# A change to a kernel

A Trainium2 kernel in raw Bass. Each change is traced through the code before it is run; then its result is given, and at the end why.

## The inputs

From the reference program:

~~~python
kernel_name = 'mk_seq_postln_d2_jaxref_r8_9fad40'
~~~

The reference program's inputs, by name, type and shape:

~~~text
L0_attn_x: float32 [32, 256, 128]
L0_attn_Wq: float32 [128, 128]
L0_attn_Wk: float32 [128, 128]
L0_attn_Wv: float32 [128, 128]
L0_attn_Wp: float32 [128, 128]
L0_attn_bp: float32 [128]
L0_attn_rel_embed: float32 [256, 128]
L0_ffn_router_w: float32 [128, 14]
L0_ffn_rms_w: float32 [14, 128]
L0_ffn_w1: float32 [14, 128, 256]
L0_ffn_w2: float32 [14, 256, 128]
L0_ffn_rms_w_s: float32 [2, 128]
L0_ffn_w1_s: float32 [2, 128, 256]
L0_ffn_w2_s: float32 [2, 256, 128]
L1_attn_ln1_g: float32 [128]
L1_attn_ln1_b: float32 [128]
L1_attn_Wk: float32 [128, 128]
L1_attn_Wv: float32 [128, 128]
L1_attn_Wr: float32 [128, 128]
L1_attn_Wo: float32 [128, 128]
L1_attn_time_decay: float32 [128]
L1_attn_time_first: float32 [128]
L1_attn_mix_k: float32 [128]
L1_attn_mix_v: float32 [128]
L1_attn_mix_r: float32 [128]
L1_attn_ln2_g: float32 [128]
L1_attn_ln2_b: float32 [128]
L1_attn_Wfk: float32 [128, 512]
L1_attn_Wfv: float32 [512, 128]
L1_attn_Wfr: float32 [128, 128]
L1_ffn_ln1_w: float32 [128]
L1_ffn_ln1_b: float32 [128]
L1_ffn_in_proj_w: float32 [384, 128]
L1_ffn_in_proj_b: float32 [384]
L1_ffn_out_proj_w: float32 [128, 128]
L1_ffn_out_proj_b: float32 [128]
L1_ffn_ln2_w: float32 [128]
L1_ffn_ln2_b: float32 [128]
L1_ffn_router_w: float32 [8, 128]
L1_ffn_w1: float32 [8, 128, 256]
L1_ffn_w2: float32 [8, 256, 128]
~~~

## The kernel

This version passes the check below. Parts that the changes do not touch are left out, as marked.

~~~python
from contextlib import ExitStack
import concourse.bass as bass
from concourse import mybir
ALU = mybir.AluOpType
ACT = mybir.ActivationFunctionType
AX = mybir.AxisListType
F32 = mybir.dt.float32
BF16 = mybir.dt.bfloat16
I32 = mybir.dt.int32
P = 128
B, T, D = 32, 256, 128
TOK = B * T
BLK = T // P
NPG = P // B
NT = TOK // P
# ... lines 16 to 24 left out
def scope(nc, ctx, tag):
    def sb(name, shape, dt=F32):
        return ctx.enter_context(nc.sbuf_tensor(f"{tag}_{name}", shape, dt))
    def psum(name):
        return ctx.enter_context(nc.psum_tensor(f"{tag}_{name}", [P, 512], F32))
# ... lines 30 to 49 left out
class Core:
    def __init__(self, nc, ctx, a):
# ... lines 52 to 60 left out
        self.x3 = dr("x3", [B, T, D])
        self.zeros = sb("zeros", [P, D])
        self.vector_passed, self.pool_passed, self.sync_passed = (
            ctx.enter_context(nc.semaphore(x)) for x in ("vector_passed", "pool_passed", "sync_passed"))
# ... lines 65 to 106 left out
def project_heads(nc, c, heads):
# ... lines 108 to 110 left out
    with ExitStack() as ctx:
        sb, psum, sem = scope(nc, ctx, "project")
# ... lines 113 to 199 left out
def attend_relative(nc, c, heads_in):
# ... lines 201 to 206 left out
    order = [0, 1, "out0", "out1", 2, 3, 4, 5, 6, 7, 8, 9, "out2", "out3", 10, 11, 12, 13, "heads", "project", 14, 15]
    late = {0: "out0", 4: "out2", 6: "heads"}
    early = {1: "out1", 5: "out3", 7: "project"}
    extras = ("out0", "out1", "out2", "out3", "heads", "project")
    MV = 32
    with ExitStack() as ctx:
# ... lines 213 to 296 left out
        def _(pe):
# ... lines 298 to 339 left out
            def turn(t, h):
                bank_free(t, h)
                n = NH * t + h - LAG
                pe.wait_ge(first_centred, n + 1)
                pe.wait_ge(centred, n + 1)
                bank = bank_of(h)
                for j in range(3):
                    mm = nc.tensor.transpose(bank[:, j * P:(j + 1) * P], score[:, (h - LAG) % RING, j * P:(j + 1) * P], c.ident[:, :])
                mm.then_inc(turned, 1)
            def extra(t, what):
# ... lines 350 to 356 left out
                elif what == "project":
# ... lines 358 to 390 left out
            def batch(t):
                v = t % 3
                first, last = t == 0, t == B
                for s in range(STEPS):
# ... lines 395 to 405 left out
                    if not (first and h < LAG) and not (last and h >= LAG):
                        turn(t, h)
                        turn(t, h + 1)
# ... lines 409 to 463 left out
        def _(dve):
# ... lines 465 to 494 left out
            def extra(t, what):
# ... lines 496 to 498 left out
                elif what == "project":
# ... lines 500 to 506 left out
            def statistics(t):
                dve.wait_ge(drained, extra_no(t + 1, "project"))
# ... lines 509 to 555 left out
        def _(pool):
# ... lines 557 to 571 left out
            def add_bias(t):
                pool.wait_ge(x_in, 16 * t + 16)
                if t > 0:
                    pool.wait_ge(drained, extra_no(t, "project"))
# ... lines 576 to 606 left out
GRP = 4
# ... lines 608 to 720 left out
def score_tokens(nc, c, ex, logit, std, shared):
    a, n = c.a, ex.n
    with ExitStack() as ctx:
# ... lines 724 to 734 left out
        groups = NT // GRP
# ... lines 736 to 744 left out
        def _(pe):
# ... lines 746 to 750 left out
            def turn(g):
                pe.wait_ge(z_ready, g + 1)
                wait_past(pe, zt_done, g - 1)
                for j in range(GRP):
                    mm = nc.tensor.transpose(turn_bank[g % 2][:, j * P:(j + 1) * P], ex.z[:, GRP * g + j, :], c.ident[:, :])
                mm.then_inc(turned, 1)
# ... lines 757 to 763 left out
            turn(0)
            for g in range(groups):
                if g + 1 < groups:
                    turn(g + 1)
                score(g)
        @block.scalar
        def _(act):
            for g in range(groups):
# ... lines 772 to 775 left out
        def _(dve):
# ... lines 777 to 803 left out
            for g in range(groups):
                if g + 2 < groups:
# ... lines 806 to 969 left out
def route(nc, c, ex, shared, func, hidden_bias, extra, out):
# ... lines 971 to 975 left out
    with ExitStack() as ctx:
# ... lines 977 to 1030 left out
        def _(sp):
# ... lines 1032 to 1049 left out
            view = out.rearrange("s (g n) d -> n s g d", n=NPG)
            for k in range(B // batches):
                sp.wait_ge(kept, batches * (k + 1))
                for n in range(NPG):
                    sp.dma_start(view[n][:, k * chunk:(k + 1) * chunk, :],
                                 c.rows[n * B:(n + 1) * B, k * chunk:(k + 1) * chunk, :]).then_inc(stored, 16)
            sp.wait_ge(stored, 16 * NPG * B // batches)
        @block.tensor
        def _(pe):
            def shared_experts(group):
# ... lines 1060 to 1073 left out
                def output(t):
                    wait_past(pe, acc_out, t - 1)
                    pe.wait_ge(s_ready, 4 * t + 4)
                    for j in range(BLK):
                        for k in range(4):
                            mm = nc.tensor.matmul(s_acc[t % 2][:, j * D:(j + 1) * D], s_hid[t % 2][:, k, j * P:(j + 1) * P],
                                                  w2s[:, k, :], start=k == 0, stop=k == 3)
                    mm.then_inc(acc_done, 1)
                turn_z(first)
                for t in range(first, last):
# ... lines 1084 to 1086 left out
                    if t > first:
                        output(t - 1)
                output(last - 1)
            def turn(s):
                if s % CH == 0:
                    q = s // CH
                    pe.wait_ge(rows_in[q % 3], 16 * (q // 3 + 1))
                wait_past(pe, rows_ready, s - 1)
                nc.tensor.transpose(turn_bank[s % 2][:, 0:P], rows_sb[:, s // CH % 3, s % CH, :], c.ident[:, :]
                                    ).then_inc(turned, 1)
# ... lines 1097 to 1105 left out
            def output(s, e):
                u = s % 2
                pe.wait_ge(hid_ready, s + 1)
                wait_past(pe, y_ready, s - 1)
                for k in range(2):
                    w = flat(ex.w2[:, bass.ds(e, 1), k * D:(k + 1) * D])
                    mm = nc.tensor.matmul(y_bank[u][:, 0:D], hid[u][:, k, :], w, start=k == 0, stop=k == 1)
                mm.then_inc(y_made, 1)
# ... lines 1114 to 1117 left out
            turn(0)
            turn(1)
            hidden(0)
            for s in range(STEPS):
                if s % CH == 0:
                    experts = experts_of(mybir.EngineType.PE, s)
                if s + 2 < STEPS:
                    turn(s + 2)
                if s + 1 < STEPS:
                    hidden(s + 1)
                output(s, experts[s % CH])
# ... lines 1129 to 1212 left out
        def _(dve):
# ... lines 1214 to 1217 left out
            def output(s):
                q = s // CH
                dve.wait_ge(y_made, s + 1)
                if q >= 2 and s % CH == 0:
                    dve.wait_ge(rows_out[q % 2], 16 * (q // 2))
                nc.vector.tensor_copy(y[:, q % 2, s % CH, :], y_bank[s % 2][:, 0:D]).then_inc(y_ready, 1)
# ... lines 1224 to 1275 left out
                s.then_inc(folded, 1)
                for t in range(BPG):
                    add_shared(t)
            due = lambda t: min(S + (t + LEAD) * S // BPG, STEPS)
            for s in range(due(0)):
                output(s)
            for t in range(B):
                steps = range(due(t), due(t + 1))
                if shared and t >= BPG:
                    add_shared(t)
                    dve.wait_ge(acc_out, t + 1)
                first_sum(t)
                for s in steps[0:2]:
                    output(s)
                second_sum(t)
                for s in steps[2:3]:
                    output(s)
                statistics(t)
                for s in steps[3:4]:
                    output(s)
                aggregate(t)
                for s in steps[4:]:
                    output(s)
                if t >= BEHIND:
                    keep(t - BEHIND)
            for t in range(B - BEHIND, B):
                keep(t)
def load_columns(sp, a, names, dst, done):
    for k, name in enumerate(names):
        sp.dma_start(dst[:, k:k + 1], a[name]).then_inc(done, 16)
def recur(nc, c, groups):
    a = c.a
    NK = 4 * D // P
    names = ("mix_k", "mix_v", "mix_r", "rwkv_ln1_g", "rwkv_ln1_b", "time_decay", "time_first", "rwkv_ln2_g", "rwkv_ln2_b")
    AHEAD, DEEP, SUMS = 1, 4, 8
    with ExitStack() as ctx:
        sb, psum, sem = scope(nc, ctx, "recur")
        raw, w_now, w_old = (sb(x, [P, 3, D]) for x in ("w_raw", "w_now", "w_old"))
        w_out, w_r = sb("w_out", [P, D]), sb("w_r", [P, D])
        w_k, w_v = sb("w_k", [P, NK * P]), sb("w_v", [P, NK, D])
        cols, rest = sb("cols", [P, len(names)]), sb("rest", [P, 3])
        decay, keep, decay_row = sb("decay", [P, 1]), sb("keep", [P, 1]), sb("decay_row", [P, T])
        wkv_eps = sb("wkv_eps", [P, 1])
        z, z2 = ([sb(f"{x}{u}", [P, BLK, D]) for u in range(2)] for x in ("z", "z2"))
        xn, yn = ([sb(f"{x}{u}", [P, 1 + T]) for u in range(2)] for x in ("xn", "yn"))
        e_k, half_tanh, gated, both = ([sb(f"{x}{u}", [P, T]) for u in range(2)] for x in ("e_k", "half_tanh", "gated", "both"))
        ekv, scan_a, scan_b, b_eps, b_inv, ratio = (sb(x, [P, T]) for x in ("ekv", "scan_a", "scan_b", "b_eps", "b_inv", "ratio"))
        relu, kk = sb("relu", [P, NK, T]), [sb(f"kk{u}", [P, NK, T]) for u in range(2)]
        half_tanh2, gated2 = sb("half_tanh2", [P, T]), sb("gated2", [P, T])
        x1, fresh = ([sb(f"{x}{u}", [P, BLK, D]) for u in range(DEEP)] for x in ("x1_", "fresh"))
        total = [sb(f"total{u}", [P, BLK, D]) for u in range(SUMS)]
        stats = [sb(f"stats{k}", [P, BLK, 6]) for k in range(3)]
        moments, scales = ([[sb(f"{x}{k}_{u}", [P, BLK, 2]) for u in range(2)] for k in range(3)] for x in ("moments", "scales"))
        shifted, minus = ([sb(f"{x}{k}", [P, BLK]) for k in range(3)] for x in ("shifted", "minus"))
        turn_bank, turn2_bank, gate_bank, out_bank = (psum(x) for x in ("turn_bank", "turn2_bank", "gate_bank", "out_bank"))
        kv_bank, key_bank = ([psum(f"{x}{u}") for u in range(2)] for x in ("kv_bank", "key_bank"))
        loaded, decayed, folded, zero_set = sem("loaded"), sem("decayed"), sem("folded"), sem("zero_set")
        z_ready, turned, xn_ready, made, exped, tanhed, o_made = (
            sem(x) for x in ("z_ready", "turned", "xn_ready", "made", "exped", "tanhed", "o_made"))
        ekv_done, a_scanned, b_scanned, eps_added, inverted, ratio_done, gated_done, x1_done, doubled = (
            sem(x) for x in ("ekv_done", "a_scanned", "b_scanned", "eps_added", "inverted", "ratio_done", "gated_done", "x1_done",
                             "doubled"))
        z2_ready, turned2, yn_ready, both_ready, r2_made, k_made, rectified, squared, tanhed2, v_made, gated2_done, totalled, kept = (
            sem(x) for x in ("z2_ready", "turned2", "yn_ready", "both_ready", "r2_made", "k_made", "rectified", "squared", "tanhed2",
                             "v_made", "gated2_done", "totalled", "kept"))
        stats_done, moments_done, shift_done, root_done, scale_done = (
            [sem(f"{x}{k}") for k in range(3)] for x in ("stats_done", "moments_done", "shift_done", "root_done", "scale_done"))
        stored, regrouped = [sem(f"stored{u}") for u in range(DEEP)], sem("regrouped")
        block = ctx.enter_context(nc.Block())
        loads = 16 * (7 + len(names))
        live = lambda t: 0 <= t < B
        turns = range(-AHEAD, B + 8)
        @block.sync
        def _(sp):
            for k, name in enumerate(("rwkv_wk", "rwkv_wv", "rwkv_wr")):
                sp.dma_start(raw[:, k, :], a[name]).then_inc(loaded, 16)
            load_columns(sp, a, names, cols, loaded)
            sp.dma_start(w_out[:, :], a["rwkv_wo"]).then_inc(loaded, 16)
            sp.dma_start(w_k[:, :], a["rwkv_wfk"]).then_inc(loaded, 16)
            sp.dma_start(w_v[:, :, :], a["rwkv_wfv"].rearrange("(k p) d -> p k d", p=P)).then_inc(loaded, 16)
            sp.dma_start(w_r[:, :], a["rwkv_wfr"]).then_inc(loaded, 16)
            def regroup(t):
                sp.wait_ge(stored[t % DEEP], 16 * (t // DEEP + 1))
                for n in range(NPG):
                    sp.dma_start(groups[n * B + t:n * B + t + 1, :, :], c.x3[t:t + 1].rearrange("o (g n) d -> n o g d", n=NPG)[n]
                                 ).then_inc(regrouped, 16)
            for t in range(B):
                sp.wait_ge(kept, t + 1)
                sp.dma_start(c.x3[t].rearrange("(j p) d -> p j d", p=P), fresh[t % DEEP][:, :, :]).then_inc(stored[t % DEEP], 16)
                if t:
                    regroup(t - 1)
            regroup(B - 1)
            sp.wait_ge(regrouped, 16 * NPG * B)
        @block.tensor
        def _(pe):
            pe.wait_ge(folded, 4)
            def turn(t):
                pe.wait_ge(z_ready, t + 1)
                wait_past(pe, xn_ready, t)
                for j in range(BLK):
                    mm = nc.tensor.transpose(turn_bank[:, j * P:(j + 1) * P], z[t % 2][:, j, :], c.ident[:, :])
                mm.then_inc(turned, 1)
            def project(t):
                u = t % 2
                pe.wait_ge(xn_ready, t + 1)
                wait_past(pe, exped, t - 1)
                wait_past(pe, ekv_done, t - 1)
                for k, out in enumerate((kv_bank[u][:, 0:T], kv_bank[u][:, T:2 * T], gate_bank[:, 0:T])):
                    if k == 2:
                        wait_past(pe, tanhed, t)
                        wait_past(pe, tanhed2, t - 3)
                    nc.tensor.matmul(out, w_now[:, k, :], xn[u][:, 1:], start=True, stop=False)
                    nc.tensor.matmul(out, w_old[:, k, :], xn[u][:, 0:T], start=False, stop=True).then_inc(made, 1)
            def output(t):
                u = t % 2
                pe.wait_ge(gated_done, t + 1)
                wait_past(pe, x1_done, t)
                wait_past(pe, gated2_done, t - 3)
                for j in range(BLK):
                    mm = nc.tensor.matmul(out_bank[:, j * D:(j + 1) * D], gated[u][:, j * P:(j + 1) * P],
                                          w_out[:, :], start=True, stop=True)
                mm.then_inc(o_made, 1)
            def turn_second(t):
                pe.wait_ge(z2_ready, t + 1)
                wait_past(pe, yn_ready, t)
                for j in range(BLK):
                    mm = nc.tensor.transpose(turn2_bank[:, j * P:(j + 1) * P], z2[t % 2][:, j, :], c.ident[:, :])
                mm.then_inc(turned2, 1)
            def keys(t):
                pe.wait_ge(both_ready, t + 1)
                for k in range(NK):
                    if k % 2 == 0:
                        wait_past(pe, rectified, 2 * (t - 1) + k // 2 + 1)
                    mm = nc.tensor.matmul(key_bank[k // 2][:, k % 2 * T:(k % 2 + 1) * T], w_k[:, k * P:(k + 1) * P], both[t % 2][:, :],
                                          start=True, stop=True)
                    if k % 2:
                        mm.then_inc(k_made, 1)
            def receptance(t):
                pe.wait_ge(yn_ready, t + 1)
                wait_past(pe, tanhed2, t)
                pe.wait_ge(tanhed, min(t + 4, B))
                for j in range(BLK):
                    mm = nc.tensor.matmul(gate_bank[:, T + j * D:T + (j + 1) * D], yn[t % 2][:, 1 + j * P:1 + (j + 1) * P], w_r[:, :],
                                          start=True, stop=True)
                mm.then_inc(r2_made, 1)
            def values(t):
                pe.wait_ge(squared, t + 1)
                wait_past(pe, gated2_done, t)
                pe.wait_ge(x1_done, min(t + 4, B))
                for j in range(BLK):
                    for k in range(NK):
                        mm = nc.tensor.matmul(out_bank[:, T + j * D:T + (j + 1) * D], kk[t % 2][:, k, j * P:(j + 1) * P], w_v[:, k, :],
                                              start=k == 0, stop=k == NK - 1)
                mm.then_inc(v_made, 1)
            for i in turns:
                if live(i - 4):
                    keys(i - 4)
                if live(i - 1):
                    project(i - 1)
                if live(i - 2):
                    output(i - 2)
                if live(i):
                    turn(i)
                if live(i - 3):
                    turn_second(i - 3)
                if live(i - 5):
                    values(i - 5)
                if live(i - 4):
                    receptance(i - 4)
        @block.scalar
        def _(act):
            act.wait_ge(loaded, loads)
            act.wait_ge(zero_set, 1)
            nc.scalar.activation(decay[:, :], cols[:, 5:6], ACT.Exp).then_inc(decayed, 1)
            act.wait_ge(decayed, 1)
            nc.scalar.activation(keep[:, :], decay[:, :], ACT.Exp, scale=-1.0).then_inc(decayed, 1)
            def normalise(src, out, scale, done):
                for j in range(BLK):
                    e = nc.scalar.activation(out[:, j, :], src[:, j, :], ACT.Identity, bias=scale[:, j, 1:2], scale=scale[:, j, 0:1])
                e.then_inc(done, 1)
            def exponents(t):
                u = t % 2
                act.wait_ge(made, 3 * t + 2)
                wait_past(act, b_scanned, t - 1)
                nc.scalar.activation(e_k[u][:, 0:1], kv_bank[u][:, 0:1], ACT.Exp, bias=cols[:, 6:7])
                nc.scalar.activation(e_k[u][:, 1:], kv_bank[u][:, 1:T], ACT.Exp).then_inc(exped, 1)
            def normalise_first(t):
                act.wait_ge(scale_done[0], t + 1)
                wait_past(act, turned, t - 1)
                normalise(c.rows[:, BLK * t:BLK * (t + 1), :], z[t % 2], scales[0][t % 2], z_ready)
            def normalise_second(t):
                act.wait_ge(scale_done[1], t + 1)
                wait_past(act, turned2, t - 1)
                normalise(x1[t % DEEP], z2[t % 2], scales[1][t % 2], z2_ready)
            def rectify(t):
                for b in range(2):
                    act.wait_ge(k_made, 2 * t + b + 1)
                    wait_past(act, squared, t)
                    nc.scalar.activation(relu[:, 2 * b:2 * b + 2, :].rearrange("p k t -> p (k t)"), key_bank[b][:, :], ACT.Relu
                                         ).then_inc(rectified, 1)
            def affine_second(t):
                act.wait_ge(turned2, t + 1)
                wait_past(act, both_ready, t - 1)
                wait_past(act, r2_made, t - 1)
                nc.scalar.activation(yn[t % 2][:, 1:], turn2_bank[:, 0:T], ACT.Identity, bias=cols[:, 8:9], scale=cols[:, 7:8]
                                     ).then_inc(yn_ready, 1)
            def add_eps(t):
                act.wait_ge(b_scanned, t + 1)
                wait_past(act, inverted, t)
                nc.scalar.activation(b_eps[:, :], scan_b[:, :], ACT.Identity, bias=wkv_eps[:, 0:1]).then_inc(eps_added, 1)
            def gate(t):
                act.wait_ge(made, 3 * t + 3)
                wait_past(act, gated_done, t - 1)
                nc.scalar.activation(half_tanh[t % 2][:, :], gate_bank[:, 0:T], ACT.Tanh, scale=0.5).then_inc(tanhed, 1)
            def square(t):
                act.wait_ge(rectified, 2 * t + 2)
                wait_past(act, v_made, t - 1)
                nc.scalar.activation(kk[t % 2][:, :, :], relu[:, :, :], ACT.Square).then_inc(squared, 1)
            def affine(t):
                act.wait_ge(turned, t + 1)
                wait_past(act, made, 3 * t - 3)
                nc.scalar.activation(xn[t % 2][:, 1:], turn_bank[:, 0:T], ACT.Identity, bias=cols[:, 4:5], scale=cols[:, 3:4]
                                     ).then_inc(xn_ready, 1)
            def normalise_third(t):
                act.wait_ge(scale_done[2], t + 1)
                if t >= DEEP:
                    act.wait_ge(stored[t % DEEP], 16 * (t // DEEP))
                normalise(total[t % SUMS], fresh[t % DEEP], scales[2][t % 2], kept)
            def gate_second(t):
                act.wait_ge(r2_made, t + 1)
                wait_past(act, gated2_done, t)
                nc.scalar.activation(half_tanh2[:, :], gate_bank[:, T:2 * T], ACT.Tanh, scale=0.5).then_inc(tanhed2, 1)
            for i in turns:
                if live(i - 1):
                    exponents(i - 1)
                if live(i - 3):
                    normalise_second(i - 3)
                if live(i):
                    normalise_first(i)
                if live(i - 4):
                    rectify(i - 4)
                if live(i - 3):
                    affine_second(i - 3)
                if live(i - 1):
                    add_eps(i - 1)
                    gate(i - 1)
                if live(i - 4):
                    square(i - 4)
                if live(i):
                    affine(i)
                if live(i - 7):
                    normalise_third(i - 7)
                if live(i - 4):
                    gate_second(i - 4)
        @block.vector
        def _(dve):
# ... lines 1532 to 1609 left out
            for i in turns:
                ahead = i + AHEAD
                if live(ahead) and ahead >= 2:
                    spread(0, ahead, c.rows[:, BLK * ahead:BLK * (ahead + 1), :])
                if live(i - 6):
                    aggregate(2, i - 6)
                if live(i - 1):
                    weigh(i - 1)
                if live(ahead) and ahead >= 2:
                    aggregate(0, ahead)
                if live(i - 1):
                    scan_weights(i - 1)
                if live(i - 2):
                    add_output(i - 2)
                if live(i - 1):
                    scan_values(i - 1)
                if live(i - 2):
                    dve.wait_ge(x1_done, i - 1)
                    spread(1, i - 2, x1[(i - 2) % DEEP])
                if live(i - 1):
                    invert(i - 1)
                if live(i - 2):
                    aggregate(1, i - 2)
                if live(i - 5):
                    gate_second(i - 5)
                if live(i - 1):
                    divide(i - 1)
                if live(i - 5):
                    add_second(i - 5)
                if live(i - 1):
                    gate(i - 1)
                if live(i - 5):
# ... lines 1642 to 1644 left out
        def _(pool):
# ... lines 1646 to 1665 left out
            for i in turns:
                if live(i + AHEAD):
                    scale(0, i + AHEAD)
                if live(i - 3):
                    add_old(i - 3)
                if live(i - 2):
                    scale(1, i - 2)
                    double(i - 2)
                if live(i - 6):
                    scale(2, i - 6)
def attend_batches(nc, c, groups, mean, rstd):
# ... lines 1677 to 1682 left out
    with ExitStack() as ctx:
# ... lines 1684 to 1691 left out
        causal_f, causal = sb("causal_f", [P, NPG * P]), sb("causal", [P, NPG * P], BF16)
# ... lines 1693 to 1696 left out
        q_blocks, k_blocks, hn_blocks = ([sb(f"{x}{v}", [P, SLOTS * NPG, HB, B]) for v in range(2)]
                                         for x in ("q_blocks", "k_blocks", "hn_blocks"))
        v_blocks = [sb(f"v_blocks{s}", [P, NPG, D]) for s in range(SLOTS)]
        centred, e_x, prob = ([sb(f"{x}{u}", [P, NPG * HB, B]) for u in range(2)] for x in ("centred", "e_x", "prob"))
        peak, total = sb("peak", [P, NPG * HB]), sb("total", [P, NPG * HB])
        recip = [sb(f"recip_{u}", [P, NPG * HB]) for u in range(2)]
        prob_t, out_t = sb("prob_t", [P, NPG * P]), sb("out_t", [P, HB, NPG, B])
# ... lines 1704 to 1725 left out
        def _(pool):
# ... lines 1727 to 1751 left out
            for b in range(HB):
                s = nc.gpsimd.affine_select(out=causal_f[b * B:(b + 1) * B, :], in_=causal_f[b * B:(b + 1) * B, :],
                                            compare_op=ALU.is_ge, fill=-BIG, base=0, pattern=[[0, NPG * HB], [-1, B]],
# ... lines 1755 to 1760 left out
            def spread(f, v):
# ... lines 1762 to 1764 left out
                rows = hn[v][:, :].rearrange("p (n s) -> p n s", s=B).unsqueeze(2).broadcast_to([P, SLOTS * NPG, HB, B])
# ... lines 1766 to 1783 left out
        def _(pe):
# ... lines 1785 to 1788 left out
            def turn(f):
                pe.wait_ge(z_ready, f + 1)
                for s in range(SLOTS):
                    mm = nc.tensor.transpose(positions(turn_bank, s), z[:, s, :], c.ident[:, :])
                mm.then_inc(turned, 1)
            def project(f, v):
                pe.wait_ge(hn_ready, f + 1)
                pe.wait_ge(q_ready, f)
                nc.tensor.matmul(q_bank[:, :], w_in[:, 0:D], hn[v][:, :], start=True, stop=True).then_inc(q_made, 1)
                pe.wait_ge(k_ready, f)
                nc.tensor.matmul(k_bank[:, :], w_in[:, D:2 * D], hn[v][:, :], start=True, stop=True).then_inc(k_made, 1)
            def scores(g, s, v):
                pe.wait_ge(softened, soft.before(g))
                nc.tensor.matmul(s_bank[:, :], ident_bf[:, :], causal[:, :], start=True, stop=False)
                for n in range(NPG):
                    q, k = (x[v][:, s * NPG + n, :, :].rearrange("p h s -> p (h s)") for x in (q_blocks, k_blocks))
                    mm = nc.tensor.matmul(s_bank[:, n * P:(n + 1) * P], q, k, start=False, stop=n == NPG - 1)
                mm.then_inc(s_made, 1)
            def value(g, s, v):
                pe.wait_ge(v_ready, g)
                for n in range(NPG):
                    rows = hn_blocks[v][:, s * NPG + n, :, :].rearrange("p h s -> p (h s)")
# ... lines 1811 to 1813 left out
            def turn_probs(g, u):
# ... lines 1815 to 1817 left out
                for n in range(NPG):
                    mm = nc.tensor.transpose(p_bank[:, n * P:(n + 1) * P], flat_p[:, n * P:(n + 1) * P], c.ident[:, :])
                mm.then_inc(p_turned, 1)
            def mix(g, s):
                pe.wait_ge(p_out, g + 1)
                pe.wait_ge(o_out, g)
                for n in range(NPG):
# ... lines 1825 to 1827 left out
            def output(g):
                pe.wait_ge(o_out, g + 1)
                pe.wait_ge(x_out, g)
                for b in range(HB):
                    mm = nc.tensor.matmul(x_bank[:, 0:D], out_t[:, b, :, :].rearrange("p n s -> p (n s)"), w_out_b[:, b, :],
                                          start=b == 0, stop=b == HB - 1)
                mm.then_inc(x_made, 1)
            def step(f, v, first=False, last=False):
                for s in range(SLOTS):
# ... lines 1837 to 1846 left out
                    if not last:
                        if s == 1:
                            turn(f + 1)
                        if s == 2:
                            project(f + 1, 1 - v)
                    if back:
                        mix(g - 2, (s - 2) % SLOTS)
                    if not first or s >= 3:
                        output(g - 3)
            turn(0)
            project(0, 0)
# ... lines 1858 to 1862 left out
            for s in range(2):
                turn_probs(NT - 2 + s, s)
                mix(NT - 2 + s, SLOTS - 2 + s)
                output(NT - 3 + s)
            output(NT - 1)
        @block.scalar
        def _(act):
# ... lines 1870 to 1888 left out
            def outputs_out(g):
                act.wait_ge(o_made, g + 1)
                act.wait_ge(x_made, g)
                nc.scalar.copy(out_t[:, :, :, :], o_bank[:, :].rearrange("p (n h s) -> p h n s", n=NPG, h=HB)
# ... lines 1893 to 1919 left out
        def _(dve):
# ... lines 1921 to 1932 left out
            def prepare(f):
                for s in range(SLOTS):
                    at = SLOTS * f + s
                    m = nc.vector.tensor_scalar(z[:, s, :], groups[:, at, :], mean[:, at:at + 1], rstd[:, at:at + 1],
# ... lines 1937 to 1955 left out
            def place_values(g, s):
                dve.wait_ge(v_made, g + 1)
                nc.vector.tensor_tensor(v_blocks[s][:, :, :], v_bank[:, :].rearrange("p (n d) -> p n d", d=D),
                                        along(column_a[:, :, :].rearrange("p h d -> p (h d)"), NPG), ALU.mult
                                        ).then_inc(v_ready, 1)
            def add(g):
# ... lines 1962 to 1965 left out
                nc.vector.tensor_tensor(c.rows[:, g, :], groups[:, g, :], fresh[:, :], ALU.add).then_inc(rows_done, 1)
# ... lines 1967 to 1991 left out
def build(nc, a, out):
    with ExitStack() as ctx:
# ... lines 1994 to 2004 left out
        groups = ctx.enter_context(nc.sbuf_tensor("groups", [P, NT, D], F32))
        recur(nc, c, groups)
        with nc.sbuf_tensor("attend1_mean", [P, NT], F32) as mean, nc.sbuf_tensor("attend1_rstd", [P, NT], F32) as rstd:
            row_stats(nc, c, "attend1", groups, mean[:, :], rstd[:, :], LN_EPS)
            attend_batches(nc, c, groups, mean, rstd)
        with ExitStack() as second:
# ... lines 2011 to 2013 left out
            route(nc, c, ex, False, ACT.Gelu, True, groups, out)
# ... lines 2015 to 2049 left out
~~~

## The check

Each version is built for the chip and then run in the instruction-level simulator with its race detector on. The run must end, and the outputs must be finite and agree with the reference within bounds. A version can fail by a data race, a semaphore race, a deadlock, NaN or inf, wrong values, a read of memory that it has not written, or a refusal by the build. The simulator fills memory that was never written with NaN and refuses most reads of bytes that still belong to an earlier tile.

## Change 1, to the kernel above

~~~diff
--- before.py
+++ after.py
@@ -1428,20 +1428,19 @@
                                               start=k == 0, stop=k == NK - 1)
                 mm.then_inc(v_made, 1)
             for i in turns:
-                if live(i - 4):
-                    keys(i - 4)
-                if live(i - 1):
-                    project(i - 1)
-                if live(i - 2):
-                    output(i - 2)
-                if live(i):
-                    turn(i)
-                if live(i - 3):
-                    turn_second(i - 3)
                 if live(i - 5):
                     values(i - 5)
                 if live(i - 4):
                     receptance(i - 4)
+                    keys(i - 4)
+                if live(i - 3):
+                    turn_second(i - 3)
+                if live(i - 2):
+                    output(i - 2)
+                if live(i - 1):
+                    project(i - 1)
+                if live(i):
+                    turn(i)
         @block.scalar
         def _(act):
             act.wait_ge(loaded, loads)
~~~

### Trace

1. The diff has one hunk, in the tensor engine's main loop of `recur`.
 - Old order in trip i: `keys(i-4)`, `project(i-1)`, `output(i-2)`, `turn(i)`, `turn_second(i-3)`, `values(i-5)`, `receptance(i-4)`.
 - New order: `values(i-5)`, `receptance(i-4)`, `keys(i-4)`, `turn_second(i-3)`, `output(i-2)`, `project(i-1)`, `turn(i)`.
 - Function bodies, banks (`kv_bank`, `gate_bank`, `out_bank`, `key_bank`, the turn banks), shapes and indices are unchanged. Each moved call carries its waits: `z2_ready`, `gated_done`, `xn_ready`, `x1_done`, `tanhed`, `yn_ready`, `squared`, `both_ready`. The scalar, vector and pool loops are unchanged.

2. `values(i-5)` now comes first. It waits `pe.wait_ge(x1_done, min(t + 4, B))`; for trip 5, t=0, the bound is 4. Does an earlier call feed it? `x1_done` is named for the output stage; by name and by `add_output(i - 2)`, entry 4 belongs to t=3, whose `o_made` comes from `output(3)`. In trip 5 that call now lies after `values(0)`. The body of `add_output` is left out, so this is a likely block at trip 5, not a proven one.

3. `receptance(i-4)` waits `pe.wait_ge(tanhed, min(t + 4, B))`. In trip 4, t=0, the bound is 4. On the scalar engine `gate(t)` does `act.wait_ge(made, 3 * t + 3)` and ends `.then_inc(tanhed, 1)`, so the fourth increment is `gate(3)`, needing `made` >= 12. Each `project` gives three increments, so trips 1 to 3 reach 9 at most; 12 needs `project(3)`, which now sits later in the tensor engine's trip 4. Receptance waits for a call queued behind it: a cycle at trip 4. In the old order `project(3)` preceded it. `wait_past` is not needed for this.

4. `keys(i-4)` after `receptance` waits `both_ready`, with `wait_past(pe, rectified, ...)`. It writes `key_bank`, which the other two do not touch. Trip 4 is already blocked above it.

5. `turn_second(i-3)` is now ahead of `project(i-1)`. In trip 3, `turn_second(0)` does `pe.wait_ge(z2_ready, t + 1)`, so `z2_ready` >= 1. Who raises it, and when? Only `normalise_second(0)` on the scalar engine, in its trip 3. That loop's trip 3 begins with `exponents(i - 1)`, that is `exponents(2)`, before `normalise_second(0)`. `exponents(2)` does `act.wait_ge(made, 3 * t + 2)`, so `made` >= 8. After `project(0)` and `project(1)`, `made` is 6. Values 7 and 8 come from `project(2)`, in the tensor engine's trip 3, now queued behind `turn_second(0)`.
 The cycle is: `turn_second(0)` waits for `normalise_second(0)`, which is behind `exponents(2)`, which waits for `project(2)`, which is behind `turn_second(0)`. Each wait stands in its engine's instruction stream, so nothing behind it starts. Step 3's cycle is therefore not the first.

6. Is anything earlier blocked? Trip 0: only `turn(0)` runs, waiting `z_ready` 1 from `normalise_first(0)` in scalar trip 0. Trip 1: `project(0)` waits `xn_ready` 1, from `affine(0)` in scalar trip 0, fed by `turn(0)`; `turn(1)` follows, fed by `normalise_first(1)` after `exponents(0)`, which needs `made` 2 from `project(0)`. No cycle.
 Trip 2: `output(0)` waits `gated_done` 1. The vector loop calls `gate(0)` in its trip 1, after `weigh(0)` and the scans; scalar trip 1 supplies `exponents(0)`, `add_eps(0)` and `gate(0)`, needing `made` 3. None of the printed calls needs `project(1)`. The vector bodies are left out, but a block there would also be a hang. Then `project(1)` brings `made` to 6 and `turn(2)` follows.

7. Does the reordering also open a race before trip 3? `output(0)` writes `out_bank` columns 0:256 and `project` writes `kv_bank` and `gate_bank`; tensor writes stay in one queue. `project(1)` still waits `wait_past(pe, tanhed, t)` before `gate_bank`. Readers keep their waits on `made` and `o_made`. No guard was removed, so no race is shown before the stop.

8. Weighing: the trip 3 cycle through `z2_ready` and `made` follows from printed lines and holds on every schedule, because the moved order on the tensor engine and the fixed order on the scalar engine are each program order within that engine's queue. The `tanhed` cycle at trip 4 and the probable `x1_done` one at trip 5 come later. The forecast is a hang with the tensor engine stopped in `turn_second(0)` and the scalar engine in `exponents(2)`.

Verdict before the run: it deadlocks (chance of passing: 2 in 100).

### Result

The version deadlocked.

~~~text
DeadlockException: Deadlock detected!
simulate(): machine quiescent with 9 timeline(s) still parked — deadlock:
  Core 0: ACT waits for PE, PE waits for ACT.
  The program has branches, so an instruction said to be still to come may never run.
  Core 0: ACT is stuck at I-30765 (EventSemaphore, just before kernel.py:1459): recur_made (Sem229) is 6 and must be >= 8. PE I-29281 (Matmult, kernel.py:1388) would add 1, but comes 7 instructions after I-29271, where PE is stuck; 89 more instructions would add to it.
  Core 0: PE is stuck at I-29271 (Matmult, kernel.py:1402): recur_z2_ready (Sem242) is 0 and must be >= 1. ACT I-30770 (Activation, kernel.py:1453) would add 1, but comes 4 instructions after I-30765, where ACT is stuck; 31 more instructions would add to it.
  Core 0: DVE is stuck at I-32113 (EventSemaphore, just before kernel.py:1550): recur_exped (Sem230) is 2 and must be >= 3. ACT I-30767 (Activation, kernel.py:1460) would add 1, but comes 2 instructions after I-30765, where ACT is stuck; 29 more instructions would add to it.
  Core 0: PL is stuck at I-33791 (EventSemaphore, just before kernel.py:1650): recur_moments_done0 (Sem116) is 4 and must be >= 5. DVE I-32118 (BNStatsAggregate, kernel.py:1544) would add 1, but comes 4 instructions after I-32113, where DVE is stuck; 27 more instructions would add to it.
  Core 0: SP is stuck at I-29014 (DMACopy, kernel.py:1364): recur_kept (Sem254) is 0 and must be >= 1. ACT I-30925 (Activation, kernel.py:1453) would add 1, but
~~~

## Why change 1 failed

Another version passed the same check. Against the failing version:

~~~diff
--- before.py
+++ after.py
@@ -1356,16 +1356,14 @@
             sp.dma_start(w_r[:, :], a["rwkv_wfr"]).then_inc(loaded, 16)
             def regroup(t):
                 sp.wait_ge(stored[t % DEEP], 16 * (t // DEEP + 1))
-                for n in range(NPG):
-                    sp.dma_start(groups[n * B + t:n * B + t + 1, :, :], c.x3[t:t + 1].rearrange("o (g n) d -> n o g d", n=NPG)[n]
-                                 ).then_inc(regrouped, 16)
+                sp.dma_start(groups[t::B, :, :], c.x3[t].rearrange("(g n) d -> n g d", n=NPG)).then_inc(regrouped, 16)
             for t in range(B):
                 sp.wait_ge(kept, t + 1)
                 sp.dma_start(c.x3[t].rearrange("(j p) d -> p j d", p=P), fresh[t % DEEP][:, :, :]).then_inc(stored[t % DEEP], 16)
                 if t:
                     regroup(t - 1)
             regroup(B - 1)
-            sp.wait_ge(regrouped, 16 * NPG * B)
+            sp.wait_ge(regrouped, 16 * B)
         @block.tensor
         def _(pe):
             pe.wait_ge(folded, 4)
@@ -1428,19 +1426,20 @@
                                               start=k == 0, stop=k == NK - 1)
                 mm.then_inc(v_made, 1)
             for i in turns:
+                if live(i - 4):
+                    keys(i - 4)
+                if live(i - 1):
+                    project(i - 1)
+                if live(i - 2):
+                    output(i - 2)
+                if live(i):
+                    turn(i)
+                if live(i - 3):
+                    turn_second(i - 3)
                 if live(i - 5):
                     values(i - 5)
                 if live(i - 4):
                     receptance(i - 4)
-                    keys(i - 4)
-                if live(i - 3):
-                    turn_second(i - 3)
-                if live(i - 2):
-                    output(i - 2)
-                if live(i - 1):
-                    project(i - 1)
-                if live(i):
-                    turn(i)
         @block.scalar
         def _(act):
             act.wait_ge(loaded, loads)
~~~

The trip-3 order in `recur`'s tensor loop causes the stop. `turn_second(0)` now precedes `project(2)` and waits `pe.wait_ge(z2_ready, t + 1)`, that is 1.

Only `normalise_second(0)` raises `z2_ready`. In the scalar loop's trip 3 it follows `exponents(2)`, which waits `act.wait_ge(made, 3 * t + 2)`, that is 8. `project(0)` and `project(1)` give 3 each, so `made` stands at 6. The next increments belong to `project(2)`, queued behind `turn_second(0)`.

The message shows the same pair: ACT at I-30765 with `recur_made` 6 of 8, and PE at I-29271 with `recur_z2_ready` 0 of 1. DVE, with `recur_exped` 2 of 3, waits on that scalar call; PL waits on DVE. These are consequences.

The second hunk cures it: `project(i - 1)` again stands before `turn_second(i - 3)`, so `made` reaches 9 in trip 3. That order also protects the original kernel, where the same waits stand.

The rule comes from the code's waits and the skill pages: ScalarE's queue is strict FIFO, and TensorE pulls only LDWEIGHTS ahead while MATMULs keep program order. The hang page names an unsatisfiable set of waits as a cause, so a chip would hang too (not run).

The trace in hindsight. Step 5 decided it; recounted, 3 * 2 + 2 = 8 against 2 * 3 = 6, matching the message. Step 3 recounts too: `tanhed` 4 needs `made` 12, while three projects give 9. That cycle lies in trip 4 and was never reached; the passing order removes it, with `project(3)` ahead of `receptance(0)`.

Step 2 rests on the left-out `add_output` and stays likely; the passing version puts `output(3)` ahead of `values(0)`. Step 6 leaned on left-out vector bodies; the result settles that doubt, since `made` 6 shows `project(1)` finished. Step 7's absence of a race was not tested beyond the stop.

To carry over. When calls in one engine's pipelined loop are reordered, walk each trip beside the other engine's printed order: a call moved ahead of a producer must not wait for something that engine issues only after waiting for that producer.
